# A change to a kernel

A Trainium2 kernel in raw Bass. Each change is traced through the code before it is run; then its result is given, and at the end why.

## The inputs

From the reference program:

~~~python
kernel_name = 'mk_metaformer_d1_conv_nchw256_42d1e8'
~~~

The reference program's inputs, by name, type and shape:

~~~text
x: float32 [4, 256, 64, 64]
L0_conv_wq: float32 [64, 256]
L0_conv_bq: float32 [64]
L0_conv_wk: float32 [64, 256]
L0_conv_bk: float32 [64]
L0_conv_wv: float32 [256, 256]
L0_conv_bv: float32 [256]
L0_ffn_attention_mask: float32 [8, 1, 1, 4096]
L0_ffn_wr: float32 [256, 1]
L0_ffn_br: float32 [1]
L0_ffn_w1: float32 [256, 1024]
L0_ffn_b1: float32 [1024]
L0_ffn_w2: float32 [1024, 256]
L0_ffn_b2: float32 [256]
~~~

## The kernel

This version passes the check below. Parts that the changes do not touch are left out, as marked.

~~~python
from contextlib import ExitStack
import concourse.bass as bass
from concourse import mybir
F32 = mybir.dt.float32
F16 = mybir.dt.float16
I32 = mybir.dt.int32
U32 = mybir.dt.uint32
ALU = mybir.AluOpType
ACT = mybir.ActivationFunctionType
AX = mybir.AxisListType
P = 128
B = 4
N = 4096
C = 256
D = 64
# ... lines 16 to 18 left out
NT = N // P
KEEP = N // 2
QB = 256
QT = QB // P
NB = N // QB
BLOCKS = B * NB
AHEAD = NB + 1
STEPS = NT // 2
UNITS = QT * (N // 512)
VW = 514
VLO = 258
ROWS = B * KEEP
FB = 256
# ... lines 32 to 36 left out
PAIRS = NB // 2
# ... lines 38 to 41 left out
BIG = 100000.0
def build(nc, x, wq, wk, wv, bq, bk, bv, wr, br, w12, b1, b2, out):
    ctx = ExitStack()
    with ctx:
        def sb(name, shape, dt):
            return ctx.enter_context(nc.sbuf_tensor(name, shape, dt))
        def sem(name):
            return ctx.enter_context(nc.semaphore(name))
# ... lines 50 to 55 left out
        ident = sb("ident", [P, P], F16)
# ... lines 57 to 74 left out
        qb = [sb(f"qb{i}", [P, N], F16) for i in range(2)]
        vs = [sb(f"vs{i}", [P, NT, VW], F16) for i in range(2)]
# ... lines 77 to 87 left out
        phi = sb("phi", [P, 4, 2, QB], F16)
        plo = sb("plo", [P, 4, 2, QB], F16)
        mpart = sb("mpart", [P, QT, 8], F32)
        mrow = sb("mrow", [P, QT], F32)
        negm = sb("negm", [P, QT], F16)
        oe = sb("oe", [P, QT, C + 1], F32)
# ... lines 94 to 103 left out
        wcol = sb("wcol", [P, NT], F32)
        wsel = sb("wsel", [P, NT], F32)
        pk = sb("pk", [P, NT, 2], F32)
        tok = sb("tok", [P, NT], I32)
        tokf = sb("tokf", [P, NT], F32)
        rbase = sb("rbase", [P, 1], F32)
        cand_i = sb("cand_i", [P, 15], I32)
        cand1 = sb("cand1", [P, 15], F32)
        keym = sb("keym", [P, NT], I32)
        key = sb("key", [P, NT], I32)
        kpart = sb("kpart", [P, NT], I32)
        khi = sb("khi", [P, NT], F32)
        klo = sb("klo", [P, NT], F32)
        val = sb("val", [P, NT], F32)
        vtmp = sb("vtmp", [P, NT], F32)
        base = sb("base", [P, 2], F32)
# ... lines 120 to 124 left out
        gt16 = sb("gt16", [P, NT], F16)
        eq16 = sb("eq16", [P, NT], F16)
        sel16 = sb("sel16", [P, NT], F16)
# ... lines 128 to 130 left out
        rank = sb("rank", [P, NT], F32)
        need = sb("need", [P, 1], F32)
        ngt = sb("ngt", [P, 1], F32)
        take = sb("take", [P, NT], F32)
        drop = sb("drop", [P, NT], F32)
        rowf = sb("rowf", [P, NT], F32)
        rowi = sb("rowi", [P, NT], I32)
# ... lines 138 to 151 left out
        starts = [sum(sizes[:i]) for i in range(len(sizes))]
        stage = p32[:, :, :, :].rearrange("p a b c -> p (a b c)")
        staged = [stage[:, a:a + n] for a, n in zip(starts, sizes)]
        split = [w[:, :, :, :].rearrange("p h a b -> p h (a b)") for w in (wq_s, wk_s, wv_s)]
        mlp_stage = vs[1][:, QT:NT, :].rearrange("p a b -> p (a b)").bitcast(F32)
        bank = [ctx.enter_context(nc.psum_tensor(f"bank{i}", [P, 512], F32)) for i in range(8)]
# ... lines 158 to 163 stand in the diff
        h_bank = [bank[0], bank[1]]
        y_bank = [bank[2], bank[3]]
        x_bank = bank[4]
# ... lines 167 to 191 left out
        vhi_ready = sem("vhi_ready")
        vlo_ready = sem("vlo_ready")
        s_done = sem("s_done")
# ... lines 195 to 200 stand in the diff
        dve_m = sem("dve_m")
        negm_ready = sem("negm_ready")
        row_done = sem("row_done")
        row_ready = sem("row_ready")
        xr_ready = sem("xr_ready")
        o_read = sem("o_read")
        dve_e = sem("dve_e")
# ... lines 208 to 210 left out
        ln_out = sem("ln_out")
        w_ready = sem("w_ready")
        res_ready = sem("res_ready")
        res_out = sem("res_out")
        dve_r = sem("dve_r")
        cnt_ready = sem("cnt_ready")
        tot_ready = sem("tot_ready")
        rows_ready = sem("rows_ready")
# ... lines 219 to 230 left out
        y_read = sem("y_read")
        z_ready = sem("z_ready")
        z_out = [sem(f"z_out{i}") for i in range(RING)]
# ... lines 234 to 241 stand in the diff
        CONSTS_DVE = 9
        def settled(eng):
            eng.sem_inc(waits_settled, 1)
        block = ctx.enter_context(nc.Block())
        @block.sync
        def _(sp):
            def of_block(view, k):
                return view[bass.ds(k, 1)].rearrange("k p t c -> p (k t) c")
# ... lines 250 to 260 left out
            def load_residual(k):
                sp.wait_ge(dve_e, k * E_N + 3)
                sp.dma_start(xr[:, :, :], of_block(x_v, k)).then_inc(xr_in, 16)
            def store_ln(k):
                sp.wait_ge(ln_ready, k * QT + QT)
                sp.dma_start(of_block(ln_v, k), lnb[:, :, :]).then_inc(ln_out, 16)
            def store_sum(k):
                sp.wait_ge(res_ready, k + 2)
# ... lines 269 to 301 left out
            sp.wait_ge(pack_out, (B - 1) * NT * 16)
            def load_ids(f, ring):
                sp.dma_start(idw[:, ring, :, :],
                             packed_v[bass.ds(f, 1)].rearrange("f p t c -> p (f t) c")).then_inc(id_in[ring], 16)
# ... lines 306 to 313 left out
            sp.wait_ge(pack_out, B * NT * 16)
            with sp.Fori(NI - NI // B, NI) as i:
                load_ids_of(i)
            sp.wait_ge(ln_out, BLOCKS * 16 + 16)
            sp.wait_ge(res_out, BLOCKS * 16 + 16)
# ... lines 319 to 321 left out
        def _(pool):
            G = nc.gpsimd
            G.memset(ident[:, :], 0.0).then_inc(consts, 1)
            G.memset(tri16[:, :], 0.0).then_inc(consts, 1)
            G.iota(tok[:, :], pattern=[[P, NT]], base=0, channel_multiplier=1).then_inc(consts, 1)
            G.iota(cand_i[:, :], pattern=[[1, 15]], base=1, channel_multiplier=0).then_inc(consts, 1)
            pool.wait_ge(consts, 4)
            G.affine_select(out=ident[:, :], in_=ident[:, :], compare_op=ALU.not_equal, fill=1.0,
                            base=0, pattern=[[-1, P]], channel_multiplier=1).then_inc(consts, 1)
            G.affine_select(out=tri16[:, :], in_=tri16[:, :], compare_op=ALU.is_ge, fill=1.0,
                            base=0, pattern=[[-1, P]], channel_multiplier=1).then_inc(consts, 1)
# ... lines 333 to 348 left out
            def residual(k):
                pool.wait_ge(xr_in, k * 16 + 16)
                G.tensor_tensor(xr[:, :, :], xr[:, :, :], bv_s[:, :, :], ALU.add).then_inc(xr_ready, 1)
            def end_sum(k):
                pool.wait_ge(ln_ready, k * QT + QT)
                pool.wait_ge(res_out, k * 16 + 16)
                G.tensor_tensor(res[:, :, :], tb[:, :, :], lnb[:, :, :], ALU.add).then_inc(res_ready, 1)
            def pack(tiles):
                for t in tiles:
                    G.indirect_dma_start(
                        out=packed, out_offset=bass.IndirectOffsetOnAxis(ap=rowi[:, t:t + 1].bitcast(U32), axis=0),
                        in_=pk[:, t, :], in_offset=None, bounds_check=ROWS - 1, oob_is_err=False,
                    ).then_inc(pack_out, 16)
            def attend(k, first, projects):
                if projects:
                    project_rstd(k + AHEAD)
                if not first:
                    end_rstd(k - 1)
                residual(k)
                if projects:
                    project_lo(k + AHEAD)
                if not first:
                    end_sum(k - 1)
# ... lines 372 to 377 left out
            with pool.Fori(1, PAIRS - 1) as i:
# ... lines 379 to 381 left out
            first_lo(NB - 2, 0)
            project_rstd(NB)
            first_lo(NB - 1, 1)
            first_lo(NB, 0)
            pool.wait_ge(smalls_in, SMALLS)
            attend(0, True, True)
# ... lines 388 to 401 stand in the diff
            end_sum(BLOCKS - 1)
            def gather(f, i, ring):
# ... lines 404 to 407 left out
                for t in range(FT):
                    G.indirect_dma_start(
                        out=rowb[:, ring % 2, t, :], out_offset=None, in_=ln_rows,
                        in_offset=bass.IndirectOffsetOnAxis(ap=idw[:, ring, t, 1:2].bitcast(U32), axis=0),
                        bounds_check=B * N - 1,
# ... lines 413 to 422 left out
            pool.wait_ge(ln_out, BLOCKS * 16 + 16)
            pool.wait_ge(res_out, BLOCKS * 16 + 16)
# ... lines 425 to 434 left out
            pool.wait_ge(rows_ready, B)
# ... lines 436 to 441 left out
        def _(act):
            A = nc.scalar
            def first_y_hi(h, r):
# ... lines 445 to 447 left out
                A.copy(yhl2[r][:, 0, :, :], y322[r][:, :, :]).then_inc(yhi_ready, 1)
            def first_y_t(h, r):
                act.wait_ge(t_done, h + 2)
                A.copy(yt2[r][:, :, :, :].rearrange("p h c n -> p (h c n)"), f16(t_bank2[r])).then_inc(yt_ready, 1)
            def y_hi(h):
                act.wait_ge(y_ready, h * QT + QT + 2)
                act.wait_ge(t_done, h + 1)
                A.copy(yhl[:, 0, :, :], y32[:, :, :]).then_inc(yhi_ready, 1)
            def y_t(h):
                act.wait_ge(t_done, h + 2)
                A.copy(yt[:, :, :, :].rearrange("p h c n -> p (h c n)"), f16(p_bank)).then_inc(yt_ready, 1)
            def kq_hi(h, par, nb, kq_bank=p_bank):
# ... lines 460 to 463 left out
                A.activation(qa[par][0:D, cols], kq_bank[0:D, QB:2 * QB], ACT.Identity, bias=bq_s[0:D, 0:1]
                             ).then_inc(kqhi_ready, 1)
            def v_hi(h, par, nb, v_bank=p_bank):
                act.wait_ge(v_done, h + 1)
                A.copy(vs[par][:, bass.ds(nb * QT, QT), 0:C], v_bank[:, :].rearrange("p (t c) -> p t c", t=QT)
                       ).then_inc(vhi_ready, 1)
            def exponent(t, j):
                act.wait_ge(s_done, t + 1)
                act.wait_ge(lo_done, t + 1)
                A.activation(p32[:, j % 2, :, :].rearrange("p m n -> p (m n)"), s_bank[j % 2][:, :], ACT.Exp
                             ).then_inc(exp_done, 1)
            def p_hi(t, j):
                act.wait_ge(exp_done, t + 3)
# ... lines 477 to 489 stand in the diff
                    p_hi(t, j)
                    if j + 1 < STEPS or following:
                        exponent(t + 1, (j + 1) % STEPS)
                    if j == 0 and not first:
                        evacuate(k - 1)
                    if j == 13 and following:
                        row(k + 1, *following)
                    if projected:
                        if j == 5:
                            y_hi(k + AHEAD)
                        elif j == 9:
                            y_t(k + AHEAD)
                        elif j == 11:
                            kq_hi(k + AHEAD, *projected)
                        elif j == 14:
                            v_hi(k + AHEAD, *projected)
# ... lines 506 to 511 left out
            def piece_hi(i):
                act.wait_ge(mlp_w_in, i * 16 + 16)
                cols = bass.ds(i * PIECE, PIECE)
                A.copy(w12_s[:, 0, cols], mlp_stage[:, cols]).then_inc(w_hi, 1)
            first_y_hi(0, 0)
            act.wait_ge(weights_in, WEIGHTS)
            for s, w in zip(staged, split):
                A.copy(w[:, 0, :], s).then_inc(w_hi, 1)
# ... lines 520 to 532 left out
            for b in range(B):
                par, k0 = b % 2, b * NB
# ... lines 535 to 540 left out
            def row_hi(f, ring, i):
                act.wait_ge(f_in[ring], (i + 1) * (FT * 16))
                act.wait_ge(ft_done, f + 1)
                A.copy(thl[:, 0, :, :], rowb[:, ring % 2, :, :]).then_inc(thi_ready, 1)
            def mlp(f, ring, i, last):
                for p in range(HC // 2):
# ... lines 547 to 555 left out
                    A.copy(hhi[:, p % 2, :, :], h32[:, p % 2, :, :]).then_inc(hhi_ready, 1)
                    if p == 0 and not last:
                        row_hi(f + 1, (ring + 1) % RING, i + (ring + 1) // RING)
            row_hi(0, 0, 0)
            with act.Fori(0, NI - 1) as i:
                for ring in range(RING):
                    mlp(i * RING + ring, ring, i, False)
            for ring in range(RING):
                mlp(NF - RING + ring, ring, NI - 1, ring == RING - 1)
        @block.vector
# ... lines 566 to 572 stand in the diff
            V.memset(ones16[:, :], 1.0).then_inc(consts_dve, 1)
            V.memset(mhalf[:, :], -0.5).then_inc(consts_dve, 1)
            V.memset(zeros[:, :], 0.0).then_inc(consts_dve, 1)
            V.memset(rbase[:, :], 0.0).then_inc(consts_dve, 1)
            dve.wait_ge(consts, 6)
            V.tensor_copy(cand1[:, :], cand_i[:, :]).then_inc(consts_dve, 1)
            V.tensor_copy(tokf[:, :], tok[:, :]).then_inc(consts_dve, 1)
            V.memset(vs[0][:, :, C:C + 1], 1.0).then_inc(consts_dve, 1)
            for i in range(2):
                V.memset(kb[i][D:D + 1, :], 1.0).then_inc(consts_dve, 1)
# ... lines 583 to 590 left out
            def var_eps(h):
# ... lines 592 to 596 left out
                V.tensor_scalar(ve[:, :], mv[:, :, 1], 1e-6, None, ALU.add).then_inc(var_ready, 1)
            def normalise(h):
                dve.wait_ge(rstd_ready, h + 1)
                dve.wait_ge(ylo_ready, h + 1)
                for t in range(QT):
                    V.tensor_scalar(y32[:, t, :], xp[:, t, :], mv[:, t, 0:1], rstd[:, t:t + 1],
                                    ALU.subtract, ALU.mult).then_inc(y_ready, 1)
            def first_normalise(h, r):
# ... lines 605 to 607 left out
                for t in range(QT):
                    V.tensor_scalar(y322[r][:, t, :], xp2[r][:, t, :], mv[:, t, 0:1], rstd[:, t:t + 1],
                                    ALU.subtract, ALU.mult).then_inc(y_ready, 1)
            def kq_lo(h, par, nb, kq_bank=p_bank):
# ... lines 612 to 615 left out
                V.scalar_tensor_tensor(out=qa[par][D:2 * D, cols], in0=kq_bank[D:2 * D, QB:2 * QB],
                                       scalar=bq_s[D:2 * D, 0:1], in1=qb[par][D:2 * D, cols],
                                       op0=ALU.add, op1=ALU.subtract).then_inc(kqlo_ready, 1)
            def v_lo(h, par, nb, v_bank=p_bank):
                dve.wait_ge(vhi_ready, h + 1)
                tiles = bass.ds(nb * QT, QT)
                V.tensor_tensor(vs[par][:, tiles, VLO:VLO + C], v_bank[:, :].rearrange("p (t c) -> p t c", t=QT),
                                vs[par][:, tiles, 0:C], ALU.subtract).then_inc(vlo_ready, 1)
            def p_lo(t, j):
                dve.wait_ge(hi_done, t + 1)
                V.tensor_tensor(plo[:, j % 4, :, :], p32[:, j % 2, :, :], phi[:, j % 4, :, :],
                                ALU.subtract).then_inc(lo_done, 1)
            def unit_max(k, u):
                dve.wait_ge(m_done, k * UNITS + u + 1)
                V.tensor_reduce(mpart[:, u // 8, u % 8:u % 8 + 1], m_bank[u % 2][:, :], AX.X, ALU.max
                                ).then_inc(m_read, 1)
            def row_max(k):
                dve.wait_ge(m_read, k * UNITS + UNITS + 2)
                V.tensor_reduce(mrow[:, :], mpart[:, :, :], AX.X, ALU.max).then_inc(dve_m, 1)
                dve.wait_ge(dve_m, k + 1)
                V.tensor_scalar(negm[:, :], mrow[:, :], -1.0, SHIFT, ALU.mult, ALU.add).then_inc(negm_ready, 1)
# ... lines 637 to 643 stand in the diff
                    dve.wait_ge(xr_ready, k + 1)
                    dve.wait_ge(res_ready, k + 1)
                    for i in range(QT):
                        V.scalar_tensor_tensor(out=tb[:, i, :], in0=oe[:, i, 0:C], scalar=rz[:, i:i + 1],
                                               in1=xr[:, i, :], op0=ALU.mult, op1=ALU.add).then_inc(dve_e, 1)
                elif part == 2:
                    dve.wait_ge(dve_e, e0 + 3)
                    for i in range(QT):
                        V.bn_stats(est[:, i, :], tb[:, i, :]).then_inc(dve_e, 1)
                elif part == 3:
                    dve.wait_ge(dve_e, e0 + 5)
                    settled(dve)
                    for i in range(QT):
                        V.bn_aggr(emv[:, i, :], est[:, i, :]).then_inc(dve_e, 1)
                    dve.wait_ge(dve_e, e0 + 7)
                    V.tensor_scalar(eve[:, :], emv[:, :, 1], 1e-5, None, ALU.add).then_inc(evar_ready, 1)
                elif part == 4:
                    dve.wait_ge(erstd_ready, k + 1)
                    dve.wait_ge(ln_out, k * 16 + 16)
                    for i in range(QT):
                        V.tensor_scalar(lnb[:, i, :], tb[:, i, :], emv[:, i, 0:1], erstd[:, i:i + 1],
                                        ALU.subtract, ALU.mult).then_inc(ln_ready, 1)
                elif part == 5:
                    dve.wait_ge(ln_ready, k * QT + QT)
                    for i in range(QT):
                        V.tensor_tensor_reduce(out=wjunk[:, i, :], in0=lnb[:, i, :], in1=wr_s[:, :], scale=1.0,
                                               scalar=0.0, op0=ALU.mult, op1=ALU.add, accum_out=wdot[:, i:i + 1]
                                               ).then_inc(dve_e, 1)
                elif part == 6:
                    dve.wait_ge(dve_e, e0 + 9)
                    V.tensor_scalar(wcol[:, bass.ds(nb * QT, QT)], wdot[:, :], br_s[:, 0:1], None, ALU.add
                                    ).then_inc(w_ready, 1)
            PART_AT = {1: 0, 2: 1, 4: 2, 5: 3, 6: 4, 7: 5, 8: 6}
            def attend(k, following, projected, ended, routed=None):
                u = 0
                for j in range(STEPS):
                    p_lo(k * STEPS + j, j)
                    if following:
                        for _ in range(UNIT_OF[j]):
                            unit_max(k + 1, u)
                            u += 1
                        if UNIT_OF[j] and u == UNITS:
                            row_max(k + 1)
                    if j in PART_AT and ended is not None:
                        end_block(k - 1, ended, PART_AT[j])
                    if projected:
                        if j == 0:
                            variance(k + AHEAD)
                        elif j == 3:
                            var_eps(k + AHEAD)
                        elif j == 4:
                            normalise(k + AHEAD)
                        elif j == 12:
# ... lines 697 to 713 stand in the diff
                    own(V.tensor_scalar(isge[:, :], sums[:, 0:15], KEEP - 0.5, None, ALU.is_ge))
                    own(V.tensor_reduce(nge[:, :], isge[:, :], AX.X, ALU.add))
                    own(V.scalar_tensor_tensor(out=base[:, col:col + 1], in0=nge[:, :], scalar=step,
                                               in1=base[:, col:col + 1], op0=ALU.mult, op1=ALU.add))
                def rank_of(col_sums, prefix):
# ... lines 719 to 781 stand in the diff
                    first_normalise(h + 2, r)
                kq_lo(h, 0, h, kq_bank2[r])
                if behind > 2:
                    first_variance(i + 1 + r, 1 - r)
                    var_eps(h + 3)
                v_lo(h, 0, h, v_bank2[r])
            def piece_lo(i):
                dve.wait_ge(w_hi, len(split) + i + 1)
                cols = bass.ds(i * PIECE, PIECE)
# ... lines 791 to 807 left out
            piece_lo(PAIRS - 1)
            kq_lo(NB, 1, 0, kq_bank2[0])
            v_lo(NB, 1, 0, v_bank2[0])
            dve.wait_ge(w_lo, len(split) + PAIRS)
            V.memset(vs[1][:, :, C:C + 1], 1.0)
# ... lines 813 to 816 left out
            for b in range(B):
                par, k0 = b % 2, b * NB
                projects, begin = b < B - 1, 1
                if b == 0:
# ... lines 821 to 829 stand in the diff
            for part in range(7):
                end_block(BLOCKS - 1, NB - 1, part)
            dve.wait_ge(res_ready, BLOCKS + 1)
# ... lines 833 to 840 left out
            def finish(f, ring, i):
                dve.wait_ge(w2_done, f * 4 + 6)
                V.tensor_tensor(yb[:, :, :], y_bank[ring % 2][:, :].rearrange("p (t c) -> p t c", t=FT), b2_s[:, :, :],
                                ALU.add).then_inc(y_read, 1)
# ... lines 845 to 849 left out
                for t in range(FT):
                    V.tensor_scalar(zb[:, ring % 2, t, :], yb[:, t, :], idw[:, ring, t, 0:1], None, ALU.mult
                                    ).then_inc(z_ready, 1)
            def mlp(f, ring, i, first, last, part=None):
                for p in range(HC // 2):
# ... lines 855 to 857 left out
                    if p == 0 and not last:
                        row_lo(f + 1, (ring + 1) % RING)
                    if p == 1 and not first:
                        finish(f - 1, (ring - 1) % RING, i if ring else i - 1)
# ... lines 862 to 868 stand in the diff
                mlp(ring, ring, 0, ring == 0, False, ring * (HC // 2))
            for ring in range(RING):
                mlp(RING + ring, ring, 1, False, False)
            with dve.Fori(2, NI - 1) as i:
# ... lines 873 to 878 left out
        def _(pe):
            mm = nc.tensor.matmul
# ... lines 881 to 883 left out
            def y_transposes(to, y):
                for s in range(2):
                    for c in range(CC):
                        for t in range(QT):
                            at = (s * CC + c) * QB + t * P
                            last = nc.tensor.transpose(f16(to)[:, at:at + P], y[:, s, t, c * P:(c + 1) * P],
                                                       ident[:, :])
                last.then_inc(t_done, 1)
            def kq_products(to, y):
                for s, w in enumerate((wk_s, wq_s)):
                    for n, (a, c2) in enumerate(TERMS):
                        for c in range(CC):
                            last = mm(to[:, s * QB:(s + 1) * QB], w[:, a, c, :], y[:, c2, c, :],
                                      start=(n == 0 and c == 0), stop=(n == 2 and c == CC - 1))
                last.then_inc(kq_done, 1)
            def v_products(to, y):
                for t in range(QT):
                    for n, (a, c2) in enumerate(TERMS):
                        for c in range(CC):
                            last = mm(to[:, t * C:(t + 1) * C], y[:, a, c, t * P:(t + 1) * P], wv_s[:, c2, c, :],
                                      start=(n == 0 and c == 0), stop=(n == 2 and c == CC - 1))
                last.then_inc(v_done, 1)
# ... lines 906 to 929 left out
            def scores(t, par, nb, j):
                pe.wait_ge(exp_done, t + 1)
                cols = bass.ds(nb * QB, QB)
                for m in range(2):
                    keys = slice((2 * j + m) * P, (2 * j + m + 1) * P)
                    o = s_bank[j % 2][:, m * QB:(m + 1) * QB]
                    mm(o, ka[par][:, keys], qa[par][:, cols], start=True, stop=False)
                    last = mm(o, kb[par][0:D + 1, keys], qb[par][0:D + 1, cols], start=False, stop=True)
                last.then_inc(s_done, 1)
            def unit(k, par, nb, u):
                pe.wait_ge(m_read, k * UNITS + u + 1)
                mm(m_bank[u % 2][:, :], qa[par][:, bass.ds(nb * QB + (u // 8) * P, P)],
                   ka[par][:, (u % 8) * 512:(u % 8 + 1) * 512], start=True, stop=True).then_inc(m_done, 1)
# ... lines 943 to 966 stand in the diff
                    mm(o[:, 0:NT], ones16[:, :], gt16[:, :], start=True, stop=True)
                    mm(o[:, NT:2 * NT], ones16[:, :], eq16[:, :], start=True, stop=True)
                    last = mm(o[:, 2 * NT:3 * NT], tri16[:, :], eq16[:, :], start=True, stop=True)
                else:
                    mm(o[:, 0:NT], ones16[:, :], sel16[:, :], start=True, stop=True)
                    last = mm(o[:, NT:2 * NT], tri16[:, :], sel16[:, :], start=True, stop=True)
                last.then_inc(tot_ready, 1)
            def attend(k, par, nb, following, projects, routed=None):
                u = 0
                for j in range(STEPS):
                    t = k * STEPS + j
                    if j + 2 < STEPS:
                        scores(t + 2, par, nb, j + 2)
                    elif following:
                        if j == STEPS - 2:
                            pe.wait_ge(row_ready, k + 2)
                        scores(t + 2, *following, j + 2 - STEPS)
                    if following:
                        for _ in range(UNIT_OF[j]):
                            unit(k + 1, *following, u)
# ... lines 987 to 995 stand in the diff
                        elif j == 9:
# ... lines 997 to 1004 stand in the diff
            def first(h, r, behind):
                first_v(h, r)
# ... lines 1007 to 1013 left out
            for h in range(2):
                first(h, h, NB)
            with pe.Fori(1, PAIRS - 1) as i:
                for r in range(2):
                    first(2 * i + r, r, NB)
            for r in range(2):
                first(NB - 2 + r, r, 2 - r)
            first_v(NB, 0)
# ... lines 1022 to 1026 left out
            pe.wait_ge(row_ready, 1)
            for j in range(2):
                scores(j, 0, 0, j)
            for b in range(B):
                par, k0 = b % 2, b * NB
# ... lines 1032 to 1042 stand in the diff
            def transpose_rows(f):
                pe.wait_ge(tlo_ready, f + 1)
                pe.wait_ge(tt_ready, f + 1)
                for h in range(2):
                    for c in range(CC):
                        for t in range(FT):
                            at = (h * CC + c) * FB + t * P
                            last = nc.tensor.transpose(f16(x_bank)[:, at:at + P], thl[:, h, t, c * P:(c + 1) * P],
                                                       ident[:, :])
                last.then_inc(ft_done, 1)
            def hidden(f, ring, p):
# ... lines 1054 to 1056 left out
                for hh in range(2):
                    units = slice((2 * p + hh) * P, (2 * p + hh + 1) * P)
                    for n, (a, c2) in enumerate(TERMS):
                        for c in range(CC):
                            last = mm(h_bank[p % 2][:, hh * FB:(hh + 1) * FB], w1_s[:, a, c, units],
                                      tt[:, ring % 2, c2, c, :], start=(n == 0 and c == 0),
                                      stop=(n == 2 and c == CC - 1))
                last.then_inc(h_done, 1)
            def second(f, ring, p):
# ... lines 1066 to 1068 left out
                for hh in range(2):
                    for t in range(FT):
                        o = y_bank[ring % 2][:, t * C:(t + 1) * C]
                        for n, (a, c2) in enumerate(TERMS):
                            h = (hhi, hlo)[a][:, p % 2, hh, t * P:(t + 1) * P]
                            last = mm(o, h, w2_s[:, c2, 2 * p + hh, :], start=(p == hh == t == n == 0),
                                      stop=(p == 3 and hh == 1 and n == 2), skip_group_check=True)
                last.then_inc(w2_done, 1)
            def mlp(f, ring, last, event=None):
                for p in range(HC // 2):
                    if p + 1 < HC // 2:
                        hidden(f, ring, p + 1)
                    elif not last:
                        hidden(f + 1, ring + 1, 0)
                    second(f, ring, p)
                    if p == 1 and not last:
# ... lines 1085 to 1091 stand in the diff
                mlp(ring, ring, False, ring * (HC // 2))
            with pe.Fori(1, NI - 1) as i:
                for ring in range(RING):
# ... lines 1095 to 1129 left out
~~~

## The check

Each version is built for the chip and then run in the instruction-level simulator with its race detector on. The run must end, and the outputs must be finite and agree with the reference within bounds. A version can fail by a data race, a semaphore race, a deadlock, NaN or inf, wrong values, a read of memory that it has not written, or a refusal by the build. The simulator fills memory that was never written with NaN and refuses most reads of bytes that still belong to an earlier tile.

## Change 1, to the kernel above

~~~diff
--- before.py
+++ after.py
@@ -158,6 +158,7 @@
         s_bank = [bank[0], bank[1]]
         m_bank = [bank[2], bank[3]]
         o_bank = [bank[4], bank[5]]
+        row_bank = m_bank[0]
         r_bank = bank[6]
         p_bank = bank[7]
         t_bank2, kq_bank2, v_bank2 = s_bank, m_bank, o_bank
@@ -195,6 +196,7 @@
         exp_done = sem("exp_done")
         hi_done = sem("hi_done")
         lo_done = sem("lo_done")
+        o_done = sem("o_done")
         pv_done = sem("pv_done")
         m_done = sem("m_done")
         m_read = sem("m_read")
@@ -234,8 +236,12 @@
         E_N = 9
         P_N = 2 * QT
         own_order = [0]
-        ROUTE_PARTS = 11
-        ROUTE_AT = {0: 0, 2: 1, 4: 2, 6: 3, 8: 4, 10: 5}
+        PIECES = (4, 3, 3, 3, 4, 3, 3, 3, 2, 3, 2)
+        ROUTE_PARTS = len(PIECES)
+        route_from = [sum(PIECES[:i]) + i for i in range(ROUTE_PARTS)]
+        ROUTE_AT = {route_from[i] + n: (i, n) for i in range(ROUTE_PARTS) for n in range(PIECES[i])}
+        SUMS_AT = {route_from[i] + (2 if i == 9 else PIECES[i]): i for i in range(ROUTE_PARTS - 1)}
+        ROUTE_BLOCKS = -(-(max(ROUTE_AT) + 1) // STEPS)
         RC_N = 10
         WEIGHTS = 5 * 16
         SMALLS = 7 * 16
@@ -388,14 +394,14 @@
             with pool.Fori(1, NB) as k:
                 attend(k, False, True)
             for b in range(1, B):
-                for nb in range(3):
+                for nb in range(1 + ROUTE_BLOCKS):
                     attend(b * NB + nb, False, b < B - 1)
                 pool.wait_ge(rows_ready, b)
-                for nb in range(3, 11):
-                    pack(range((nb - 3) * 4, (nb - 2) * 4))
-                    attend(b * NB + nb, False, b < B - 1)
+                for n in range(NT // 4):
+                    pack(range(n * 4, n * 4 + 4))
+                    attend(b * NB + 1 + ROUTE_BLOCKS + n, False, b < B - 1)
                 pool.wait_ge(pack_out, b * NT * 16)
-                with pool.Fori(11, NB - 1) as nb:
+                with pool.Fori(1 + ROUTE_BLOCKS + NT // 4, NB - 1) as nb:
                     attend(b * NB + nb, False, b < B - 1)
                 attend(b * NB + NB - 1, False, b < B - 2)
             end_rstd(BLOCKS - 1)
@@ -477,13 +483,13 @@
                 act.wait_ge(pv_done, t + 1)
                 A.copy(phi[:, j % 4, :, :], p32[:, j % 2, :, :]).then_inc(hi_done, 1)
             def evacuate(k):
+                act.wait_ge(o_done, k + 1)
+                A.copy(oe[:, 0, :], o_bank[0][:, 0:C + 1]).then_inc(o_read, 1)
                 act.wait_ge(pv_done, k * STEPS + STEPS + 4)
-                for i in range(QT):
-                    last = A.copy(oe[:, i, :], o_bank[i][:, 0:C + 1])
-                last.then_inc(o_read, 1)
+                A.copy(oe[:, 1, :], o_bank[1][:, 0:C + 1]).then_inc(o_read, 1)
             def row(k, par, nb):
                 act.wait_ge(row_done, k + 1)
-                A.copy(qb[par][D:D + 1, bass.ds(nb * QB, QB)], r_bank[D:D + 1, 0:QB]).then_inc(row_ready, 1)
+                A.copy(qb[par][D:D + 1, bass.ds(nb * QB, QB)], row_bank[D:D + 1, 0:QB]).then_inc(row_ready, 1)
             def attend(k, following, projected, first=False):
                 for j in range(STEPS):
                     t = k * STEPS + j
@@ -566,7 +572,7 @@
         def _(dve):
             V = nc.vector
             for s, n in ((y_ready, 2), (ylo_ready, 1), (t_done, 1), (vlo_ready, 1), (exp_done, 2), (lo_done, 2),
-                         (pv_done, 4), (m_read, 2), (o_read, 1), (dve_e, E_N), (res_ready, 1), (ln_out, 16),
+                         (pv_done, 4), (m_read, 2), (o_read, QT), (dve_e, E_N), (res_ready, 1), (ln_out, 16),
                          (res_out, 16), (ft_done, 1), (tt_ready, 1), (gelu_done, 2), (hlo_ready, 2), (w2_done, 2),
                          (y_read, 2)):
                 dve.sem_inc(s, n)
@@ -637,7 +643,7 @@
             def end_block(k, nb, part):
                 e0 = k * E_N + E_N
                 if part == 0:
-                    dve.wait_ge(o_read, k + 2)
+                    dve.wait_ge(o_read, k * QT + 2 * QT)
                     V.reciprocal(rz[:, :], oe[:, :, C]).then_inc(dve_e, 1)
                 elif part == 1:
                     dve.wait_ge(dve_e, e0 + 1)
@@ -697,17 +703,20 @@
                             kq_lo(k + AHEAD, *projected)
                         elif j == 15:
                             v_lo(k + AHEAD, *projected)
-                    if routed and j in ROUTE_AT and routed[1] + ROUTE_AT[j] < ROUTE_PARTS:
-                        route(routed[0], routed[1] + ROUTE_AT[j])
-            def route(b, part):
+                    if routed and routed[1] * STEPS + j in ROUTE_AT:
+                        part, piece = ROUTE_AT[routed[1] * STEPS + j]
+                        route(routed[0], part, (piece,))
+            def route(b, part, pieces):
                 def own(ins):
                     ins.then_inc(dve_r, 1)
                     own_order[0] += 1
                     dve.wait_ge(dve_r, own_order[0])
-                def count(vals, col, step):
+                def candidates(col, step):
                     own(V.tensor_scalar(cand[:, :], cand1[:, :], step, base[:, col:col + 1], ALU.mult, ALU.add))
+                def compare(vals):
                     own(V.tensor_tensor(cmp[:, :, :], vals[:, :].unsqueeze(1).to_broadcast([P, 15, NT]),
                                         cand[:, :].unsqueeze(2).to_broadcast([P, 15, NT]), ALU.is_ge))
+                def count():
                     with nc.allow_low_precision(reason="counts up to 32 are exact"):
                         V.tensor_reduce(cnt[:, :], cmp[:, :, :], AX.X, ALU.add).then_inc(cnt_ready, 1)
                 def advance(col, step):
@@ -719,63 +728,75 @@
                     own(V.tensor_tensor_scan(csum[:, :], zeros[:, :], col_sums, 0.0, ALU.add, ALU.add))
                     own(V.tensor_tensor(cexc[:, :], csum[:, :], col_sums, ALU.subtract))
                     own(V.tensor_tensor(rank[:, :], cexc[:, :], prefix, ALU.add))
-                sums = r_bank[:, QB:QB + 3 * NT]
+                sums = r_bank[:, 0:3 * NT]
                 steps = (4096.0, 256.0, 16.0, 1.0)
-                if part > 0:
-                    dve.wait_ge(tot_ready, b * RC_N + part)
-                if part == 0:
-                    dve.wait_ge(w_ready, (b + 1) * NB)
-                    own(V.tensor_copy(wsel[:, :], wcol[:, :]))
-                    w_i = wsel[:, :].bitcast(I32)
-                    own(V.tensor_scalar(keym[:, :], w_i, 31, -2147483648, ALU.arith_shift_right, ALU.bitwise_or))
-                    own(V.tensor_tensor(key[:, :], w_i, keym[:, :], ALU.bitwise_xor))
-                    own(V.tensor_scalar(kpart[:, :].bitcast(U32), key[:, :].bitcast(U32), 16, None,
-                                        ALU.logical_shift_right))
-                    own(V.tensor_copy(khi[:, :], kpart[:, :]))
-                    own(V.tensor_scalar(kpart[:, :], key[:, :], 65535, None, ALU.bitwise_and))
-                    own(V.tensor_copy(klo[:, :], kpart[:, :]))
-                    own(V.memset(base[:, :], 0.0))
-                    count(khi, 0, steps[0])
-                elif part < 4:
-                    advance(0, steps[part - 1])
-                    count(khi, 0, steps[part])
-                elif part == 4:
-                    advance(0, steps[3])
-                    own(V.tensor_scalar(vtmp[:, :], klo[:, :], 1.0, None, ALU.add))
-                    own(V.scalar_tensor_tensor(out=vtmp[:, :], in0=khi[:, :], scalar=base[:, 0:1], in1=vtmp[:, :],
-                                               op0=ALU.is_equal, op1=ALU.mult))
-                    own(V.tensor_scalar(val[:, :], khi[:, :], base[:, 0:1], 70000.0, ALU.is_gt, ALU.mult))
-                    own(V.scalar_tensor_tensor(out=val[:, :], in0=val[:, :], scalar=-1.0, in1=vtmp[:, :],
-                                               op0=ALU.add, op1=ALU.add))
-                    count(val, 1, steps[0])
-                elif part < 8:
-                    advance(1, steps[part - 5])
-                    count(val, 1, steps[part - 4])
-                elif part == 8:
-                    advance(1, steps[3])
-                    own(V.tensor_scalar(gt16[:, :], val[:, :], base[:, 1:2], None, ALU.is_gt))
-                    V.tensor_scalar(eq16[:, :], val[:, :], base[:, 1:2], None, ALU.is_equal).then_inc(cnt_ready, 1)
-                elif part == 9:
-                    own(V.tensor_reduce(ngt[:, :], sums[:, 0:NT], AX.X, ALU.add))
-                    own(V.tensor_scalar(need[:, :], ngt[:, :], -1.0, float(KEEP), ALU.mult, ALU.add))
-                    rank_of(sums[:, NT:2 * NT], sums[:, 2 * NT:3 * NT])
-                    own(V.scalar_tensor_tensor(out=take[:, :], in0=rank[:, :], scalar=need[:, 0:1], in1=eq16[:, :],
-                                               op0=ALU.is_lt, op1=ALU.mult))
-                    V.tensor_tensor(sel16[:, :], take[:, :], gt16[:, :], ALU.add).then_inc(cnt_ready, 1)
-                    own(V.tensor_scalar(drop[:, :], rank[:, :], 1.0, need[:, 0:1], ALU.add, ALU.is_equal))
-                    own(V.tensor_tensor(drop[:, :], drop[:, :], eq16[:, :], ALU.mult))
-                    own(V.tensor_scalar(drop[:, :], drop[:, :], -1.0, 1.0, ALU.mult, ALU.add))
-                    own(V.tensor_tensor(pk[:, :, 0], wsel[:, :], drop[:, :], ALU.mult))
-                    own(V.tensor_copy(pk[:, :, 1].bitcast(I32), tokf[:, :]))
-                    own(V.tensor_scalar(tokf[:, :], tokf[:, :], float(N), None, ALU.add))
-                else:
-                    rank_of(sums[:, 0:NT], sums[:, NT:2 * NT])
-                    own(V.scalar_tensor_tensor(out=rowf[:, :], in0=rank[:, :], scalar=rbase[:, 0:1], in1=sel16[:, :],
-                                               op0=ALU.add, op1=ALU.mult))
-                    own(V.tensor_scalar(take[:, :], sel16[:, :], -BIG, BIG, ALU.mult, ALU.add))
-                    own(V.tensor_tensor(rowf[:, :], rowf[:, :], take[:, :], ALU.add))
-                    own(V.tensor_scalar(rbase[:, :], rbase[:, :], float(KEEP), None, ALU.add))
-                    V.tensor_copy(rowi[:, :], rowf[:, :]).then_inc(rows_ready, 1)
+                for piece in pieces:
+                    if part > 0 and piece == 0:
+                        dve.wait_ge(tot_ready, b * RC_N + part)
+                    if part < 8 and piece >= PIECES[part] - 2:
+                        if piece == PIECES[part] - 2:
+                            compare(khi if part < 4 else val)
+                        else:
+                            count()
+                    elif part == 0 and piece == 0:
+                        dve.wait_ge(w_ready, (b + 1) * NB)
+                        own(V.tensor_copy(wsel[:, :], wcol[:, :]))
+                        w_i = wsel[:, :].bitcast(I32)
+                        own(V.tensor_scalar(keym[:, :], w_i, 31, -2147483648, ALU.arith_shift_right, ALU.bitwise_or))
+                        own(V.tensor_tensor(key[:, :], w_i, keym[:, :], ALU.bitwise_xor))
+                        own(V.tensor_scalar(kpart[:, :].bitcast(U32), key[:, :].bitcast(U32), 16, None,
+                                            ALU.logical_shift_right))
+                    elif part == 0:
+                        own(V.tensor_copy(khi[:, :], kpart[:, :]))
+                        own(V.tensor_scalar(kpart[:, :], key[:, :], 65535, None, ALU.bitwise_and))
+                        own(V.tensor_copy(klo[:, :], kpart[:, :]))
+                        own(V.memset(base[:, :], 0.0))
+                        candidates(0, steps[0])
+                    elif part < 4:
+                        advance(0, steps[part - 1])
+                        candidates(0, steps[part])
+                    elif part == 4 and piece == 0:
+                        advance(0, steps[3])
+                    elif part == 4:
+                        own(V.tensor_scalar(vtmp[:, :], klo[:, :], 1.0, None, ALU.add))
+                        own(V.scalar_tensor_tensor(out=vtmp[:, :], in0=khi[:, :], scalar=base[:, 0:1], in1=vtmp[:, :],
+                                                   op0=ALU.is_equal, op1=ALU.mult))
+                        own(V.tensor_scalar(val[:, :], khi[:, :], base[:, 0:1], 70000.0, ALU.is_gt, ALU.mult))
+                        own(V.scalar_tensor_tensor(out=val[:, :], in0=val[:, :], scalar=-1.0, in1=vtmp[:, :],
+                                                   op0=ALU.add, op1=ALU.add))
+                        candidates(1, steps[0])
+                    elif part < 8:
+                        advance(1, steps[part - 5])
+                        candidates(1, steps[part - 4])
+                    elif part == 8 and piece == 0:
+                        advance(1, steps[3])
+                    elif part == 8:
+                        own(V.tensor_scalar(gt16[:, :], val[:, :], base[:, 1:2], None, ALU.is_gt))
+                        V.tensor_scalar(eq16[:, :], val[:, :], base[:, 1:2], None, ALU.is_equal).then_inc(cnt_ready, 1)
+                    elif part == 9 and piece == 0:
+                        own(V.tensor_reduce(ngt[:, :], sums[:, 0:NT], AX.X, ALU.add))
+                        own(V.tensor_scalar(need[:, :], ngt[:, :], -1.0, float(KEEP), ALU.mult, ALU.add))
+                        rank_of(sums[:, NT:2 * NT], sums[:, 2 * NT:3 * NT])
+                    elif part == 9 and piece == 1:
+                        own(V.scalar_tensor_tensor(out=take[:, :], in0=rank[:, :], scalar=need[:, 0:1],
+                                                   in1=eq16[:, :], op0=ALU.is_lt, op1=ALU.mult))
+                        V.tensor_tensor(sel16[:, :], take[:, :], gt16[:, :], ALU.add).then_inc(cnt_ready, 1)
+                    elif part == 9:
+                        own(V.tensor_scalar(drop[:, :], rank[:, :], 1.0, need[:, 0:1], ALU.add, ALU.is_equal))
+                        own(V.tensor_tensor(drop[:, :], drop[:, :], eq16[:, :], ALU.mult))
+                        own(V.tensor_scalar(drop[:, :], drop[:, :], -1.0, 1.0, ALU.mult, ALU.add))
+                        own(V.tensor_tensor(pk[:, :, 0], wsel[:, :], drop[:, :], ALU.mult))
+                        own(V.tensor_copy(pk[:, :, 1].bitcast(I32), tokf[:, :]))
+                        own(V.tensor_scalar(tokf[:, :], tokf[:, :], float(N), None, ALU.add))
+                    elif piece == 0:
+                        rank_of(sums[:, 0:NT], sums[:, NT:2 * NT])
+                    else:
+                        own(V.scalar_tensor_tensor(out=rowf[:, :], in0=rank[:, :], scalar=rbase[:, 0:1],
+                                                   in1=sel16[:, :], op0=ALU.add, op1=ALU.mult))
+                        own(V.tensor_scalar(take[:, :], sel16[:, :], -BIG, BIG, ALU.mult, ALU.add))
+                        own(V.tensor_tensor(rowf[:, :], rowf[:, :], take[:, :], ALU.add))
+                        own(V.tensor_scalar(rbase[:, :], rbase[:, :], float(KEEP), None, ALU.add))
+                        V.tensor_copy(rowi[:, :], rowf[:, :]).then_inc(rows_ready, 1)
             def first(i, r, behind):
                 h = 2 * i + r
                 if behind > 1:
@@ -821,9 +842,9 @@
                     attend(0, (par, 1), (1 - par, 1), None)
                 else:
                     attend(k0, (par, 1), (1 - par, 1) if projects else None, NB - 1)
-                    for nb, part in ((1, 0), (2, len(ROUTE_AT))):
-                        attend(k0 + nb, (par, nb + 1), (1 - par, nb + 1) if projects else None, nb - 1, (b - 1, part))
-                    begin = 3
+                    for nb in range(1, 1 + ROUTE_BLOCKS):
+                        attend(k0 + nb, (par, nb + 1), (1 - par, nb + 1) if projects else None, nb - 1, (b - 1, nb - 1))
+                    begin = 1 + ROUTE_BLOCKS
                 with dve.Fori(begin, NB - 1) as nb:
                     attend(k0 + nb, (par, nb + 1), (1 - par, nb + 1) if projects else None, nb - 1)
                 attend(k0 + NB - 1, (1 - par, 0) if projects else None, (par, 0) if b < B - 2 else None, NB - 2)
@@ -862,7 +883,7 @@
                     if p == 2 and not last:
                         rows_t(f + 1, (ring + 1) % RING)
                     if part is not None and part + p < ROUTE_PARTS:
-                        route(B - 1, part + p)
+                        route(B - 1, part + p, range(PIECES[part + p]))
             row_lo(0, 0)
             rows_t(0, 0)
             for ring in range(RING):
@@ -943,24 +964,36 @@
             def max_row(k):
                 pe.wait_ge(negm_ready, k + 1)
                 for i in range(QT):
-                    last = mm(r_bank[D:D + 1, i * P:(i + 1) * P], negm[:, i:i + 1], ident[:, :], start=True, stop=True)
+                    last = mm(row_bank[D:D + 1, i * P:(i + 1) * P], negm[:, i:i + 1], ident[:, :], start=True, stop=True)
                 last.then_inc(row_done, 1)
+            def p_v_tile(par, j, m, i):
+                v_hi1 = vs[par][:, 2 * j + m, 0:C + 1]
+                v_lo = vs[par][:, 2 * j + m, VLO:VLO + C]
+                ph = phi[:, j % 4, m, i * P:(i + 1) * P]
+                pl = plo[:, j % 4, m, i * P:(i + 1) * P]
+                begin, end = j == 0 and m == 0, j == STEPS - 1 and m == 1
+                mm(o_bank[i][:, 0:C + 1], ph, v_hi1, start=begin, stop=False, skip_group_check=True)
+                mm(o_bank[i][:, 0:C], ph, v_lo, start=False, stop=False, skip_group_check=True)
+                return mm(o_bank[i][:, 0:C + 1], pl, v_hi1, start=False, stop=end, skip_group_check=True)
             def p_v(t, par, j):
                 pe.wait_ge(lo_done, t + 3)
                 for m in range(2):
-                    v_hi1 = vs[par][:, 2 * j + m, 0:C + 1]
-                    v_lo = vs[par][:, 2 * j + m, VLO:VLO + C]
                     for i in range(QT):
-                        ph = phi[:, j % 4, m, i * P:(i + 1) * P]
-                        pl = plo[:, j % 4, m, i * P:(i + 1) * P]
-                        begin, end = j == 0 and m == 0, j == STEPS - 1 and m == 1
-                        mm(o_bank[i][:, 0:C + 1], ph, v_hi1, start=begin, stop=False, skip_group_check=True)
-                        mm(o_bank[i][:, 0:C], ph, v_lo, start=False, stop=False, skip_group_check=True)
-                        last = mm(o_bank[i][:, 0:C + 1], pl, v_hi1, start=False, stop=end, skip_group_check=True)
+                        last = p_v_tile(par, j, m, i)
+                last.then_inc(pv_done, 1)
+            def p_v_at_edge(k, t, par, j):
+                pe.wait_ge(lo_done, t + 3)
+                for i in range(QT):
+                    if j == 0:
+                        pe.wait_ge(o_read, k * QT + i + 1)
+                    for m in range(2):
+                        last = p_v_tile(par, j, m, i)
+                    if j == STEPS - 1 and i < QT - 1:
+                        last.then_inc(o_done, 1)
                 last.then_inc(pv_done, 1)
             def route_sums(b, e):
                 pe.wait_ge(cnt_ready, b * RC_N + e + 1)
-                o = r_bank[:, QB:QB + 3 * NT]
+                o = r_bank[:, 0:3 * NT]
                 if e < 8:
                     last = mm(o[:, 0:15], ones16[:, :], cnt[:, :], start=True, stop=True)
                 elif e == 8:
@@ -987,9 +1020,12 @@
                             u += 1
                         if j == 13:
                             max_row(k + 1)
-                    if j == 0:
-                        pe.wait_ge(o_read, k + 1)
-                    p_v(t, par, j)
+                    if routed and routed[1] * STEPS + j in SUMS_AT:
+                        route_sums(routed[0], SUMS_AT[routed[1] * STEPS + j])
+                    if j in (0, STEPS - 1):
+                        p_v_at_edge(k, t, par, j)
+                    else:
+                        p_v(t, par, j)
                     if projects:
                         if j == 7:
                             transpose_y(k + AHEAD)
@@ -997,8 +1033,6 @@
                             project_kq(k + AHEAD)
                         elif j == 12:
                             project_v(k + AHEAD)
-                    if routed and j in ROUTE_AT and routed[1] + ROUTE_AT[j] < RC_N:
-                        route_sums(routed[0], routed[1] + ROUTE_AT[j])
             def image_ready(b):
                 pe.wait_ge(kqlo_ready, b * NB + NB)
                 pe.wait_ge(vlo_ready, b * NB + NB + 1)
@@ -1032,11 +1066,14 @@
                 projects, begin = b < B - 1, 0
                 if b > 0:
                     attend(k0, par, 0, (par, 1), projects)
-                    for nb, part in ((1, 0), (2, len(ROUTE_AT))):
-                        attend(k0 + nb, par, nb, (par, nb + 1), projects, (b - 1, part))
-                    begin = 3
-                with pe.Fori(begin, NB - 1) as nb:
-                    attend(k0 + nb, par, nb, (par, nb + 1), projects)
+                    for nb in range(1, 1 + ROUTE_BLOCKS):
+                        attend(k0 + nb, par, nb, (par, nb + 1), projects, (b - 1, nb - 1))
+                    begin = (1 + ROUTE_BLOCKS) // 2
+                with pe.Fori(begin, PAIRS - 1) as i:
+                    for r in range(2):
+                        nb = 2 * i + r
+                        attend(k0 + nb, par, nb, (par, nb + 1), projects)
+                attend(k0 + NB - 2, par, NB - 2, (par, NB - 1), projects)
                 if b < B - 1:
                     image_ready(b + 1)
                 attend(k0 + NB - 1, par, NB - 1, (1 - par, 0) if projects else None, b < B - 2)
@@ -1085,7 +1122,7 @@
                         transpose_rows(f + 1)
                     if event is not None and event + p < RC_N:
                         route_sums(B - 1, event + p)
-            pe.wait_ge(o_read, BLOCKS + 1)
+            pe.wait_ge(o_read, BLOCKS * QT + QT)
             transpose_rows(0)
             hidden(0, 0, 0)
             for ring in range(RING):
~~~

### Trace

1. The hunks in order.
- Names: `row_bank = m_bank[0]` (bank 2); new semaphore `o_done`.
- Constants: `PIECES`, `route_from`, `ROUTE_AT`, `SUMS_AT`, `ROUTE_BLOCKS`.
- Pool: blocks around the pack of `packed` are renumbered by `ROUTE_BLOCKS`.
- ACT: `evacuate` is split into two copies, each raising `o_read`; `row` reads `row_bank`.
- DVE: `o_read` starts at `QT`; `end_block` part 0 waits `k * QT + 2 * QT`; `route` is cut into pieces; `sums` moves to `r_bank[:, 0:96]`; three routed blocks are unrolled.
- PE: `max_row` writes `row_bank`; `p_v_tile` and `p_v_at_edge` are new; `route_sums` moves before the product; the block loop goes by pairs; the final `o_read` wait is rescaled.

2. Constants. NT = 32, STEPS = 16, NB = 16, PAIRS = 8, QT = 2. Eleven pieces entries give `route_from` = 0, 5, 9, 13, 17, 22, 26, 30, 34, 37, 41. The keys of `ROUTE_AT` are 0-3, 5-7, 9-11, 13-15, 17-20, 22-24, 26-28, 30-32, 34-35, 37-39, 41-42. `SUMS_AT` is 4, 8, 12, 16, 21, 25, 29, 33, 36, 39. `-(-(43) // 16)` is 3, so slot 42 (block nb = 3, j = 10) is covered.

3. Does the row in bank 2 collide with the maxima? `max_row(k)` waits `negm_ready` k+1. That follows `row_max`, which waits `m_read >= k * UNITS + UNITS + 2`, so all 16 DVE reads of that block are over. The next write to `m_bank[0]` is `unit(..., 0)` of the next block, whose own wait `k * UNITS + 1` says nothing of the ACT read. PE has however passed `pe.wait_ge(row_ready, k + 2)` at j = 14, before the next block's units. For block 0 the line is `pe.wait_ge(row_ready, 1)`. Units all precede `max_row` at j = 13, since it needs their maxima. Both row matmuls and each unit use `start=True`, so cleared bits harm nothing. Lines 1022 to 1026, which set up block 0, are left out. The bank is ordered on what is printed.

4. Bank 2 is also `kq_bank2[0]` and `y_bank[0]`. The prologue use precedes block 0's units on it, and the last block has `following` None, so no row is pending when the MLP begins.

5. `o_done`: `p_v_at_edge` at j = 15 raises it on the third product of m = 1 for i = 0, once per block. `evacuate(k)` waits k+1, exactly that block's. The Trainium skill's TensorE page states that matmuls complete in program order, so all bank 4 sums have landed. Bank 5 may still be written while ACT reads bank 4; they are distinct banks. The second copy keeps `pv_done >= k * STEPS + STEPS + 4`, the full block plus the initial 4.

6. `o_read`, initial 2. Block 0 waits 1 then 2: both pass. Block 1 waits 3 and 4, met by the first and second copies of `evacuate(0)`. Block 63 waits 127 and 128; after 63 evacuations the value is 2 + 126 = 128. The last wait is 130, after 64. DVE part 0 for block k waits 2k+4, the value after both copies of k. For k = 0 that is 4. These counts agree.

7. Could the earlier copy overwrite `oe[:, 0, :]` while DVE still reads the previous block? PE waits `lo_done >= t + 3` at j = 15 before the i = 0 products. With 2 initial increments that is `p_lo` of step 15, after part 1 at j = 2. Part 2 itself waits `dve_e` e0+3, the completions of the instructions reading `oe`, and sits at j = 4. The read is finished before `o_done` can rise.

8. The product order changes from m outside to i outside only at the edges. Start falls on m = 0 at j = 0 and stop on m = 1 at j = 15 for each bank separately. `phi` and `plo` are released by `pv_done` on the last product in both forms. Accumulation is preserved.

9. Route pieces. Parts 0 and 4 have four pieces, the last two being `compare` and `count`; parts 1 to 3 and 5 to 7 have three. `compare` takes `khi` below part 4 and `val` from 4, as before. `cmp`, `cand`, `kpart` and `base` cross piece boundaries in SBUF, and `own` has waited for each. `cnt` is not owned, but its next writer follows `tot_ready`, which follows the matmul that read it. `cnt_ready` gains 8 + 1 + 1 = 10 per image, equal to `RC_N`. `own_order` advances only in Python-unrolled calls, since the Fori calls pass no `routed`.

10. Part 9: `sel16` is produced at slot 38, and PE sums at 39. Its overwrite of `sums` comes after `rank_of` at slot 37. Piece 2 at slot 39 uses `rank`, `need`, `eq16`, `wsel` and no PSUM, so DVE does not touch bank 6 beside PE. Part 10 at slot 41 waits for ten totals.

11. `wcol`: `wsel` is copied at slot 0 of block nb = 1; the new image's first write to `wcol` is part 6 at j = 8. The copy is owned, so no value is lost.

12. Can PE and DVE wait in a ring? PE at slot 4 waits for the count at DVE slot 3. DVE through slot 3 needs scores, exponents and units already issued by PE. At slot 16 PE waits for DVE slot 15, which includes `v_lo`; that needs `v_hi` at ACT step 14 and `project_v` from PE step 12. `p_hi` at step 15 needs the product four steps back and the exponent of its own step, whose scores PE issues at step 13, and `p_lo` at 15 needs that `p_hi`. At slot 29 `max_row` needs `row_max`, in a DVE step no later than 13, ahead of any later routed wait. DVE slot 5 waits PE slot 4, whose `scores(t + 2)` needs the exponent of step 4, and that needs `p_lo` of step 2. Every wait points backward.

13. Pool waits `rows_ready` after blocks 0 to 3. DVE through nb = 3, j = 10 needs `end_rstd` and `end_sum` of block 2, which Pool issues in `attend(3)`. That comes before the wait, so no ring forms. Packs then run n = 0 to 7 with blocks 4 to 11, Fori covers 12 to 14, and 15 follows. The next image rewrites `pk` at its slot 39, after Pool's `pack_out` wait reached DVE through `xr_ready` and `res_ready`.

14. PE loop: `begin` is (1+3)//2 = 2, giving nb 4 to 13, then 14, then 15 explicitly. Image 0 gives 0 to 13, 14, 15. DVE gives 1 to 3, 4 to 14, 15. All engines cover 16 blocks per image.

15. `r_bank[:, 0:96]` overlaps the old row columns, which no printed line uses any more. Parts in the MLP use bank 6 too, apart from banks 0 to 4. Operands keep their types, engines and partitions. The DVE read at slot 5 follows `tot_ready`, and PE rewrites only after the next `cnt_ready`.

16. No fault was found. The riskiest new access is the row in bank 2, closed by `pe.wait_ge(row_ready, k + 2)`; next is the early copy of bank 4, closed by `o_done` and the ordered matmuls. The forecast is that the version passes, with residual doubt in the hidden prologue lines.

Verdict before the run: it passes the check (chance of passing: 86 in 100).

### Result

The version passed the check.

## Why change 1 passed

A near version failed with a data race:

~~~text
PsumBankConflict: PSUM bank conflict (core 0): PE WRITE(bank6) and the earlier DVE READ(bank6) both use PSUM bank 6, partitions 64-95, and nothing orders them: the earlier instruction is DVE instruction #1277 and engine PE is only synchronized with DVE instructions through #1275.
Prior Instruction I-4621 : DVE TensorScalarPtr wait:S[tot_ready]>=3 out=[dt.float32@isge_set:[[15, 128], [1, 15]]] in=[dt.float32@bank6_set+256:[[512, 128], [1, 15]], 2047.5] op0=AluOpType.is_ge reverse0=False op1=AluOpType.bypass reverse1=False apply_transpose=False is_tensor_scalar_addr=False is_scalar_tensor_tensor=False is_tensor_tensor_scan=False negate_second_output=False  update:S[dve_r]++1
[cut]
~~~

From that version to this one:

~~~diff
--- before.py
+++ after.py
@@ -159,4 +159,5 @@
         m_bank = [bank[2], bank[3]]
         o_bank = [bank[4], bank[5]]
+        row_bank = m_bank[0]
         r_bank = bank[6]
         p_bank = bank[7]
@@ -489,5 +490,5 @@
             def row(k, par, nb):
                 act.wait_ge(row_done, k + 1)
-                A.copy(qb[par][D:D + 1, bass.ds(nb * QB, QB)], r_bank[D:D + 1, 0:QB]).then_inc(row_ready, 1)
+                A.copy(qb[par][D:D + 1, bass.ds(nb * QB, QB)], row_bank[D:D + 1, 0:QB]).then_inc(row_ready, 1)
             def attend(k, following, projected, first=False):
                 for j in range(STEPS):
@@ -728,5 +729,5 @@
                     own(V.tensor_tensor(cexc[:, :], csum[:, :], col_sums, ALU.subtract))
                     own(V.tensor_tensor(rank[:, :], cexc[:, :], prefix, ALU.add))
-                sums = r_bank[:, QB:QB + 3 * NT]
+                sums = r_bank[:, 0:3 * NT]
                 steps = (4096.0, 256.0, 16.0, 1.0)
                 for piece in pieces:
@@ -964,5 +965,5 @@
                 pe.wait_ge(negm_ready, k + 1)
                 for i in range(QT):
-                    last = mm(r_bank[D:D + 1, i * P:(i + 1) * P], negm[:, i:i + 1], ident[:, :], start=True, stop=True)
+                    last = mm(row_bank[D:D + 1, i * P:(i + 1) * P], negm[:, i:i + 1], ident[:, :], start=True, stop=True)
                 last.then_inc(row_done, 1)
             def p_v_tile(par, j, m, i):
@@ -993,5 +994,5 @@
             def route_sums(b, e):
                 pe.wait_ge(cnt_ready, b * RC_N + e + 1)
-                o = r_bank[:, QB:QB + 3 * NT]
+                o = r_bank[:, 0:3 * NT]
                 if e < 8:
                     last = mm(o[:, 0:15], ones16[:, :], cnt[:, :], start=True, stop=True)
~~~

The easiest place to break was PSUM bank 6. Each `advance` reads `sums` there on DVE, and routing is now spread over almost every step.

In the near version `max_row` also wrote `r_bank[D:D + 1, ...]`, in partitions 64-95. Its message names a DVE read that waits `S[tot_ready]>=3`. That is part 3 of the first routed image, whose piece 0 sits at slot 13, so j = 13 of its block. PE issues `max_row(k + 1)` at the same j. It waits only `negm_ready`, which `row_max` raises before the `route` call. That wait does not cover the read at #1277, and the message has PE "only synchronized with DVE instructions through #1275". Different columns do not help: the PSUM page sets the conflict by bank and 32-partition quadrant.

`row_bank = m_bank[0]` takes the row out of bank 6. In bank 2 the row follows every maximum read, through `dve.wait_ge(m_read, k * UNITS + UNITS + 2)` and `negm_ready`. ACT's copy ends before the next units, through `pe.wait_ge(row_ready, k + 2)`. In bank 6 the sums then alternate through `cnt_ready` and `tot_ready`.

The original kernel kept both in bank 6, but its parts ran at j = 0 to 10. In the first routed block, PE's `route_sums` at j = 10 waited for the count issued after that part's reads. In the second, part 10 read the sums at j = 8 with no count after it, and the `lo_done` wait of the product at j = 12 put that read before `max_row`. No part ran at j = 13.

On a chip. No chip run of this version is shown, and a pass in the simulator leaves that open.

The trace in hindsight. The forecast was right. Step 3 decided it, tracing the row in bank 2 through `m_read`, `negm_ready` and `row_ready`; steps 10 and 15 cover bank 6. The trace never says that slot 13 put a DVE read of bank 6 beside `max_row`, which is why the row had to leave. Step 13 is false in one detail: DVE through nb = 3, j = 10 does not need `end_sum` of block 2. Part 1 of block k waits `res_ready` for k + 1, and with the initial 1 that is met by `end_sum` of the blocks before k, so for block 2 up to block 1. Its conclusion that no ring forms still holds. Steps 3 and 12 lean on the left-out `UNIT_OF`, step 3 also on the unprinted set-up of block 0, and steps 4 and 15 on unprinted uses of the banks. For the simulator, the pass settles the prologue doubt and the ring questions of steps 12 and 13.

To carry over. When work that reads PSUM is spread over more loop steps, list every other engine's access to the same bank and 32-partition quadrant at each new step, and check that its wait covers the moved read even where the columns differ.
